# A change to a kernel

A Trainium2 kernel in raw Bass. Each change is traced through the code before it is run; then its result is given, and at the end why.

## The inputs

From the reference program:

~~~python
kernel_name = 'mk_conv_seq_d4_conv_nhwc768_r4_56dfe1'
~~~

The reference program's inputs, by name, type and shape:

~~~text
x: float32 [8, 16, 16, 192]
L0_conv_n1_w: float32 [192]
L0_conv_n1_b: float32 [192]
L0_conv_qkv_w: float32 [192, 576]
L0_conv_qkv_b: float32 [576]
L0_conv_proj_w: float32 [192, 192]
L0_conv_proj_b: float32 [192]
L0_conv_rel_pos_h: float32 [27, 16]
L0_conv_rel_pos_w: float32 [27, 16]
L0_conv_n2_w: float32 [192]
L0_conv_n2_b: float32 [192]
L0_conv_lin1_w: float32 [192, 768]
L0_conv_lin1_b: float32 [768]
L0_conv_lin2_w: float32 [768, 192]
L0_conv_lin2_b: float32 [192]
L1_conv_ln1_g: float32 [192]
L1_conv_ln1_b: float32 [192]
L1_conv_qkv_w: float32 [192, 576]
L1_conv_qkv_b: float32 [576]
L1_conv_proj_w: float32 [192, 192]
L1_conv_proj_b: float32 [192]
L1_conv_rel_pos_h: float32 [27, 16]
L1_conv_rel_pos_w: float32 [27, 16]
L1_conv_ln2_g: float32 [192]
L1_conv_ln2_b: float32 [192]
L1_conv_mlp_w1: float32 [192, 768]
L1_conv_mlp_b1: float32 [768]
L1_conv_mlp_w2: float32 [768, 192]
L1_conv_mlp_b2: float32 [192]
L2_conv_w1r: float32 [8, 24, 24]
L2_conv_w1i: float32 [8, 24, 24]
L2_conv_b1r: float32 [8, 24]
L2_conv_b1i: float32 [8, 24]
L2_conv_w2r: float32 [8, 24, 24]
L2_conv_w2i: float32 [8, 24, 24]
L2_conv_b2r: float32 [8, 24]
L2_conv_b2i: float32 [8, 24]
L3_conv_w1: float32 [2, 8, 24, 24]
L3_conv_b1: float32 [2, 8, 24]
L3_conv_w2: float32 [2, 8, 24, 24]
L3_conv_b2: float32 [2, 8, 24]
~~~

## The kernel

This version passes the check below. Parts that the changes do not touch are left out, as marked.

~~~python
import concourse.bass as bass
from concourse import mybir
from contextlib import ExitStack
F32 = mybir.dt.float32
F32R = mybir.dt.float32r
BF16 = mybir.dt.bfloat16
ALU = mybir.AluOpType
ACT = mybir.ActivationFunctionType
AX = mybir.AxisListType
B, HH, WW, C = 8, 16, 16, 192
PAIRS = B // 2
WS = 14
NH, HD = 12, 16
HALF = WS // 2 * WS
WIN = WS * WS
CUT = 2 * (HH * WW - WIN)
TOK = 2 * HH * WW
TILES = 5
SIZE = [HALF] * 4 + [CUT]
START = [HALF * t for t in range(5)]
KEYS = [HALF] * 4 + [CUT + 1]
G = C // 96
HG = NH // G
KSLOT = 4 * HD
RW = 2 * WS
QSLOT = KSLOT + 2 * RW
RT = 2 * WS - 1
UROW = 2 * RT * NH
MLP = 4 * C
MC = MLP // 128
QSCALE = HD ** -0.5
EPS = [1e-5, 1e-6]
BIG = -1.0e30
QUAD = 4
QUADS = NH // QUAD
CK = CUT + 2
CLASSES = 128
FREQ = HH * (WW // 2 + 1)
FC = FREQ // 2
LAMBDA = 0.01
FWD = [1.0 / 16, 1.0]
INV = [1.0 / 16, 1.0 / 256]
def unit_order():
    order = []
    for k in range(2 * QUADS):
        heads = [(k // QUADS, QUAD * (k % QUADS) + e) for e in range(QUAD)]
        cut = [(None, 2 * k - 2), (None, 2 * k - 1)] if 1 <= k <= QUADS else []
        order += heads[:1] + cut[:1] + heads[1:2] + cut[1:] + heads[2:]
    return order
SEQ = unit_order()
STEPS = len(SEQ)
SLOTS = [(j, part) for j, (a, _) in enumerate(SEQ) for part in (("full",) if a is not None else ("pad", "cut"))]
S_BANKS = (0, 1, 6, 7)
OUT_BANKS = (4, 5)
def slot(j, part):
    return SLOTS.index((j, part))
def quad(j):
    a, h = SEQ[j]
    if a is not None:
        k = QUADS * a + h // QUAD
        return k % 2, h % QUAD == 0, h % QUAD == QUAD - 1
    return h // 2 % 2, h % 2 == 0, h % 2 == 1
OUT_UNITS = [j for j in range(STEPS) if quad(j)[2]]
def free_output(j):
    mine = [n for n, u in enumerate(OUT_UNITS) if u < j and quad(u)[0] == quad(j)[0]]
    return mine[-1] + 1 if mine else 0
def build(nc, d):
    with ExitStack() as ctx:
        def sb(name, shape):
            return ctx.enter_context(nc.sbuf_tensor(name, shape, F32))
        def sem(name):
            return ctx.enter_context(nc.semaphore(name))
        bank = [ctx.enter_context(nc.psum_tensor(f"bank{i}", [128, 512], F32)) for i in range(8)]
# ... lines 74 to 80 left out
def attention_loop(nc, d, bank, setup, preset, weights, ident, half_pow):
    with ExitStack() as ctx:
        def sb(name, shape, dtype=F32):
            return ctx.enter_context(nc.sbuf_tensor(name, shape, dtype))
        def sem(name):
            return ctx.enter_context(nc.semaphore(name))
# ... lines 87 to 94 left out
        affine = [sb(f"affine{l}", [96, 4, G]) for l in range(2)]
        q_class = sb("q_class", [CLASSES, CUT], BF16)
        cut_mask = sb("cut_mask", [CLASSES, 2 * CK], BF16)
        pad_mask = sb("pad_mask", [CLASSES, 2 * WIN], BF16)
        pad_keys = sb("pad_keys", [QSLOT, WIN], F32R)
        x_in = sb("x_in", [128, TILES, C])
# ... lines 101 to 113 left out
        QT = 3
# ... lines 115 to 126 left out
        PS = 4
# ... lines 128 to 135 left out
        names = ("x_loaded moments_ready rstd_ready veps_ready xn_ready xT_done xT_lo xT_hi q_done q_copied "
                 "qT_done qT_lo qT_hi dist_done dist_lo dist_hi dist_stored kv_done kv_hi kv_lo kT_done k_even "
                 "k_odd q_hi q_placed rel_placed qaug_done qaug_act qaug_dve scores_done max_ready exp_done "
                 "inv_ready probs_ready probsT_done probsT_hi probsT_lo pv_done oT_ready proj_done base_ready "
                 "mid_ready midb_ready up_done gelu_done down_done out_ready stored order_dve").split()
        S = {n: sem(n) for n in names}
        rel_loaded = [sem(f"rel_loaded{t}") for t in range(TILES)]
        PER = dict(moments_ready=10, veps_ready=10, rstd_ready=10, xn_ready=10, xT_done=2, xT_lo=2, xT_hi=2,
                   q_done=5, q_copied=5, qT_done=1, qT_lo=1, qT_hi=1, dist_done=10, dist_lo=5, dist_hi=5,
                   dist_stored=80, kv_done=5, kv_hi=5, kv_lo=5, kT_done=10, k_even=10, k_odd=10, q_hi=5, q_placed=5,
                   rel_placed=5, qaug_done=15, qaug_act=8, qaug_dve=7, scores_done=len(SLOTS), max_ready=STEPS,
                   exp_done=STEPS, inv_ready=STEPS, probs_ready=STEPS, probsT_done=STEPS, probsT_hi=STEPS,
                   probsT_lo=STEPS, pv_done=STEPS, oT_ready=len(OUT_UNITS), proj_done=5, base_ready=1, mid_ready=5,
                   midb_ready=1, up_done=6, gelu_done=6, down_done=5, out_ready=5, order_dve=39)
        block = ctx.enter_context(nc.Block())
        def need(eng, name, n, k):
            eng.wait_ge(S[name], n * PER[name] + k)
        def v_parts(t):
            v = v_pad[0:KEYS[t], t, :, :].rearrange("p h s -> p (h s)")
            return [bass.AP(v.tensor, v.offset + HD * z, [v.ap[0], [QUAD * 128, QUADS], [128 + 32, QUAD], [1, HD]])
                    for z in range(2)]
        SETUP = 16 * (13 * 2 + 5)
        @block.sync
        def _(sp):
            def load(dst, src):
                sp.dma_start(dst, src).then_inc(setup, 16)
            def load_x(i):
                sp.dma_start(x_in[0:HALF, 0:4, :],
                             d["x"][i, 0:4 * HALF, :].rearrange("(t n) c -> n t c", t=4)).then_inc(S["x_loaded"], 16)
                sp.dma_start(x_in[0:CUT, 4, :], d["x"][i, 4 * HALF:TOK, :]).then_inc(S["x_loaded"], 16)
            load_x(0)
            load(ident[:, :], d["ident"])
            load(stage[:, 0:CUT], d["q_class"])
            load(stage[:, CUT:CUT + 2 * CK], d["cut_mask"])
            load(stage[:, CUT + 2 * CK:CUT + 2 * CK + 2 * WIN], d["pad_mask"])
            load(stage[KSLOT:QSLOT, 1024:1024 + TOK + 2], d["onehot"])
            for l in range(2):
# ... lines 173 to 186 left out
            U, UO = d["dist"].tensor, UROW * TOK
            def gather(t, l, part, dims, first, at, count):
                src = bass.AP(U, l * UO + first, dims + [[1, WS * NH]])
                sp.dma_start(rel[at:at + count, t, part * WS * NH:(part + 1) * WS * NH], src)\
                    .then_inc(rel_loaded[t], 16)
            with sp.Fori(0, PAIRS) as i:
                for l in range(2):
# ... lines 194 to 200 left out
                    R, D = UROW, NH
# ... lines 202 to 237 left out
        def _(pool):
# ... lines 239 to 251 left out
            def rsqrt(n, l, k):
                for t in range(TILES):
                    c = 5 * (k - 1) + t + 1
                    need(pool, "moments_ready", n, c)
                    g.tensor_tensor(veps[:, t:t + 1], moments[:, t, 1:2], eps[:, l, 0:1], ALU.add)\
                        .then_inc(S["veps_ready"], 1)
                    need(pool, "veps_ready", n, c)
                    g.tensor_tensor(rstd[:, t:t + 1], veps[:, t:t + 1], half_pow[:, 0:1], ALU.pow)\
                        .then_inc(S["rstd_ready"], 1)
            def normalise(n, j):
                need(pool, "inv_ready", n, j + 1)
                rows, k, m, step = (HALF, 2, WIN, WIN) if SEQ[j][0] is not None else (CUT, 2, CUT + 1, CK)
                p = probs[0:rows, j % PS, 0:k * step].rearrange("p (k m) -> p k m", k=k)[:, :, 0:m]
                g.tensor_tensor(p, p, inv_sum[0:rows, j % PS, 0:k].unsqueeze(2).to_broadcast([rows, k, m]),
                                ALU.mult).then_inc(S["probs_ready"], 1)
            def add_bias(dst, src, b):
                g.tensor_tensor(dst[0:HALF, 0:4, :], src[0:HALF, 0:4, :],
                                b[0:HALF, :].unsqueeze(1).to_broadcast([HALF, 4, C]), ALU.add)
                return g.tensor_tensor(dst[0:CUT, 4, :], src[0:CUT, 4, :], b[0:CUT, :], ALU.add)
# ... lines 271 to 285 left out
            with pool.Fori(0, PAIRS) as i:
                for l in range(2):
# ... lines 288 to 293 left out
                    for t in range(TILES):
                        place_q(n, t)
                    for j in range(STEPS):
                        normalise(n, j)
                    rsqrt(n, l, 2)
# ... lines 299 to 301 left out
        def _(dve):
# ... lines 303 to 308 left out
            dve.wait_ge(preset, PRESETS)
            v.tensor_copy(q_class[:, :], stage[:, 0:CUT]).then_inc(weights, 1)
            v.tensor_copy(cut_mask[:, :], stage[:, CUT:CUT + 2 * CK]).then_inc(weights, 1)
            v.tensor_copy(pad_mask[:, :], stage[:, CUT + 2 * CK:CUT + 2 * CK + 2 * WIN]).then_inc(weights, 1)
            hot = stage[KSLOT:QSLOT, 1024:1024 + TOK + 2]
            v.tensor_copy(pad_keys[KSLOT:QSLOT, :], hot[:, 0:WIN]).then_inc(weights, 1)
# ... lines 315 to 318 left out
            def after(n, ins):
                chain[0] += 1
                ins.then_inc(S["order_dve"], 1)
                need(dve, "order_dve", n, chain[0])
# ... lines 323 to 335 left out
            def normal(n, src, k, t):
                need(dve, "moments_ready", n, 5 * (k - 1) + t + 1)
                need(dve, "rstd_ready", n, 5 * (k - 1) + t + 1)
                v.tensor_scalar(xn[0:SIZE[t], t, :], src[0:SIZE[t], t, :], moments[0:SIZE[t], t, 0:1],
                                rstd[0:SIZE[t], t:t + 1], ALU.subtract, ALU.mult).then_inc(S["xn_ready"], 1)
            def attend(n, j):
                a, h = SEQ[j]
                sl = j % PS
                if a is not None:
                    k = slot(j, "full")
                    need(dve, "scores_done", n, k + 1)
                    v.tensor_reduce(neg_max[0:HALF, sl, 0:2], bank[S_BANKS[k % 4]][0:HALF, 0:2 * WIN]
                                    .rearrange("p (r m) -> p r m", r=2), AX.X, ALU.max,
                                    negate=True).then_inc(S["max_ready"], 1)
                    return
                k = slot(j, "pad")
                need(dve, "scores_done", n, k + 1)
                v.tensor_reduce(neg_pad[:, :], bank[S_BANKS[k % 4]][0:CUT, 0:2 * WIN]
                                .rearrange("p (r m) -> p r m", r=2), AX.X, ALU.max, negate=True)
                k = slot(j, "cut")
                need(dve, "scores_done", n, k + 1)
                s = bank[S_BANKS[k % 4]][0:CUT, 0:2 * CK].rearrange("p (e m) -> p e m", e=2)
                after(n, v.tensor_reduce(neg_real[:, :], s[:, :, 0:CUT], AX.X, ALU.max, negate=True))
                after(n, v.tensor_tensor(neg_pad[:, :], neg_pad[:, :], s[:, :, CUT], ALU.subtract))
                after(n, v.tensor_tensor(neg_max[0:CUT, sl, :], neg_real[:, :], neg_pad[:, :], ALU.min))
                v.tensor_tensor(pad_bias[:, sl, :], s[:, :, CUT], neg_max[0:CUT, sl, :], ALU.add)\
                    .then_inc(S["max_ready"], 1)
            def invert(n, j):
                sl = j % PS
                need(dve, "exp_done", n, j + 1)
                rows = HALF if SEQ[j][0] is not None else CUT
                if SEQ[j][0] is None:
                    mass = probs[0:CUT, sl, 0:2 * CK].rearrange("p (e m) -> p e m", e=2)[:, :, CUT]
                    after(n, v.tensor_tensor(row_sum[0:CUT, sl, :], row_sum[0:CUT, sl, :], mass, ALU.add))
                v.reciprocal(inv_sum[0:rows, sl, :], row_sum[0:rows, sl, :]).then_inc(S["inv_ready"], 1)
            def probsT_low(n, j):
                need(dve, "probsT_hi", n, j + 1)
                rows, m = (HALF, 4 * HALF) if SEQ[j][0] is not None else (CUT + 1, 2 * CUT)
                v.tensor_tensor(probsT[0:rows, j % 2, 1, 0:m], bank[2 + j % 2][0:rows, 0:m],
                                probsT[0:rows, j % 2, 0, 0:m].bitcast(F32), ALU.subtract)\
                    .then_inc(S["probsT_lo"], 1)
            def copy_odd(n, t):
                for b in range(2):
                    need(dve, "kT_done", n, 2 * t + b + 1)
                    v.tensor_copy(k_aug[0:KSLOT, 6 * b + 1:6 * b + 6:2, START[t]:START[t] + KEYS[t]],
                                  bank[6 + b][KSLOT:128, 0:3 * KEYS[t]].rearrange("p (k m) -> p k m", k=3))\
                        .then_inc(S["k_odd"], 1)
            def place_rel(n, t):
                dve.wait_ge(rel_loaded[t], n * (32 if t < 4 else 192) + (32 if t < 4 else 192))
                if t >= QT:
                    need(dve, "qaug_done", n, 3 * (t - QT) + 3)
                q = q_tok[0:SIZE[t], t % QT, :].rearrange("p (h s) -> p h s", s=QSLOT)
                src = rel[0:SIZE[t], t, :].rearrange("p (r h) -> p h r", h=NH)
                after(n, v.tensor_copy(q[:, :, KSLOT:KSLOT + RW], src))
                v.tensor_tensor(q[:, :, KSLOT + RW:QSLOT], src, q[:, :, KSLOT:KSLOT + RW].bitcast(F32), ALU.subtract)\
                    .then_inc(S["rel_placed"], 1)
            def copy_qaug(n, t):
                for b in range(3):
                    c = 3 * t + b
                    if c % 2:
                        need(dve, "qaug_done", n, c + 1)
                        v.tensor_copy(q_aug[:, 4 * b:4 * b + 4, START[t]:START[t] + SIZE[t]],
                                      bank[4 + c % 4][0:QSLOT, 0:4 * SIZE[t]].rearrange("p (k m) -> p k m", k=4))\
                            .then_inc(S["qaug_dve"], 1)
            with dve.Fori(0, PAIRS) as i:
                for l in range(2):
# ... lines 402 to 411 left out
                    v.tensor_copy(qT[:, 0, :], bank[0][0:96, :]).then_inc(S["qT_lo"], 1)
                    for t in range(TILES):
                        need(dve, "dist_done", n, 2 * t + 1)
                        v.tensor_copy(dist[0:SIZE[t], t, :].rearrange("p (r h) -> p r h", h=NH)[:, :, 0:HG],
                                      bank[2 + 2 * t % 4][0:SIZE[t], 0:2 * RT * HG]
                                      .rearrange("p (r h) -> p r h", h=HG)).then_inc(S["dist_lo"], 1)
                    for t in range(TILES):
                        need(dve, "kv_hi", n, t + 1)
                        k = k_tok[0:KEYS[t], t % 2, :].rearrange("p (h d z c) -> p h d z c", d=2, z=2, c=HD)
                        src = bank[t % 2][0:KEYS[t], 0:C].rearrange("p (h c) -> p h c", c=HD)
                        wide = [KEYS[t], NH, 2, HD]
                        v.tensor_tensor(k[:, :, :, 1, :], src.unsqueeze(2).to_broadcast(wide),
                                        k[:, :, :, 0, :].bitcast(F32), ALU.subtract)
                        hi, lo = v_parts(t)
                        v.tensor_tensor(lo, bank[t % 2][0:KEYS[t], C:2 * C].rearrange("p (q e c) -> p q e c", e=QUAD, c=HD),
                                        hi.bitcast(F32), ALU.subtract).then_inc(S["kv_lo"], 1)
                        if t >= 1:
                            copy_odd(n, t - 1)
                    copy_odd(n, TILES - 1)
                    for t in range(TILES):
                        if t >= QT:
                            copy_qaug(n, t - QT)
                        place_rel(n, t)
                    for t in range(TILES - QT, TILES):
                        copy_qaug(n, t)
                    for j in range(STEPS + 3):
                        if j < STEPS:
                            attend(n, j)
                        if 1 <= j <= STEPS:
                            invert(n, j - 1)
                        if j >= 3:
                            probsT_low(n, j - 3)
                    def add_attention(t):
                        need(dve, "proj_done", n, t + 1)
                        v.tensor_tensor(x_mid[l][0:SIZE[t], t, :], bank[2 + t % 2][0:SIZE[t], 0:C],
                                        x_mid[l][0:SIZE[t], t, :], ALU.add).then_inc(S["mid_ready"], 1)
                    need(dve, "base_ready", n, 1)
                    residual_norm(n, x_mid[l], 2, ("mid_ready", n), add_attention)
                    need(dve, "xT_done", n, 2)
                    v.tensor_scalar(xT[0:96, 0, 0:TOK], bank[0][0:96, :], affine[l][:, 2, 0:1], affine[l][:, 3, 0:1],
                                    ALU.mult, ALU.add).then_inc(S["xT_lo"], 1)
                    need(dve, "midb_ready", n, 1)
                    def add_mlp(t):
                        need(dve, "down_done", n, t + 1)
                        v.tensor_tensor(x_mid[l][0:SIZE[t], t, :], bank[2 + t % 4][0:SIZE[t], 0:C],
                                        x_mid[l][0:SIZE[t], t, :], ALU.add).then_inc(S["out_ready"], 1)
                    assert chain[0] == PER["order_dve"], chain[0]
                    if l == 0:
                        chain[0] = 0
                        residual_norm(n + 1, x_mid[0], 1, ("out_ready", n), add_mlp)
                    else:
                        for t in range(TILES):
                            add_mlp(t)
                        need(dve, "out_ready", n, 5)
        @block.scalar
        def _(act):
            s = nc.scalar
            act.wait_ge(setup, SETUP)
            act.wait_ge(preset, PRESETS)
            act.wait_ge(weights, WEIGHTS)
            def exps(n, j):
                a, h = SEQ[j]
                sl = j % PS
                need(act, "max_ready", n, j + 1)
                if j >= PS:
                    need(act, "probsT_done", n, j - PS + 1)
                if a is not None:
                    b = bank[S_BANKS[slot(j, "full") % 4]]
                    for r in range(2):
                        last = s.activation(probs[0:HALF, sl, r * WIN:(r + 1) * WIN], b[0:HALF, r * WIN:(r + 1) * WIN],
                                            ACT.Exp, bias=neg_max[0:HALF, sl, r:r + 1],
                                            accum_out=row_sum[0:HALF, sl, r:r + 1])
                else:
                    b = bank[S_BANKS[slot(j, "cut") % 4]]
                    for e in range(2):
                        s.activation(probs[0:CUT, sl, e * CK:e * CK + CUT], b[0:CUT, e * CK:e * CK + CUT], ACT.Exp,
                                     bias=neg_max[0:CUT, sl, e:e + 1], accum_out=row_sum[0:CUT, sl, e:e + 1])
                    for e in range(2):
                        b = bank[S_BANKS[slot(j, "pad") % 4]][0:CUT, WIN * e:WIN * e + WIN]
                        last = s.activation(b, b, ACT.Exp, bias=pad_bias[:, sl, e:e + 1],
                                            accum_out=probs[0:CUT, sl, e * CK + CUT:e * CK + CUT + 1])
                last.then_inc(S["exp_done"], 1)
            def copy_even(n, t):
                for b in range(2):
                    need(act, "kT_done", n, 2 * t + b + 1)
                    s.activation(k_aug[0:KSLOT, 6 * b:6 * b + 5:2, START[t]:START[t] + KEYS[t]],
                                 bank[6 + b][0:KSLOT, 0:3 * KEYS[t]].rearrange("p (k m) -> p k m", k=3),
                                 ACT.Copy).then_inc(S["k_even"], 1)
            def probsT_high(n, j):
                need(act, "probsT_done", n, j + 1)
                if j >= 2:
                    need(act, "pv_done", n, j - 1)
                rows, m = (HALF, 4 * HALF) if SEQ[j][0] is not None else (CUT + 1, 2 * CUT)
                s.activation(probsT[0:rows, j % 2, 0, 0:m], bank[2 + j % 2][0:rows, 0:m], ACT.Copy)\
                    .then_inc(S["probsT_hi"], 1)
            def copy_oT(n, j):
                need(act, "pv_done", n, j + 1)
                a, h = SEQ[j]
                b = bank[OUT_BANKS[quad(j)[0]]]
                if a is not None:
                    s.activation(oT[:, h // QUAD, WIN * a:WIN * a + WIN], b[:, 0:WIN], ACT.Copy)\
                        .then_inc(S["oT_ready"], 1)
                else:
                    s.activation(oT[:, h // 2, 4 * HALF:TOK], b[:, 0:CUT], ACT.Copy).then_inc(S["oT_ready"], 1)
            with act.Fori(0, PAIRS) as i:
                for l in range(2):
                    n = 2 * i + l
                    need(act, "xT_done", n, 1)
                    s.activation(xT[0:96, 1, 0:TOK], bank[1][0:96, :], ACT.Identity, bias=affine[l][:, 1, 1:2],
                                 scale=affine[l][:, 0, 1:2]).then_inc(S["xT_hi"], 1)
                    for t in range(TILES):
                        need(act, "q_done", n, t + 1)
                        s.activation(q_flat[0:SIZE[t], t, :], bank[4 + t % 2][0:SIZE[t], 0:C], ACT.Copy)\
                            .then_inc(S["q_copied"], 1)
                    need(act, "qT_done", n, 1)
                    s.activation(qT[:, 1, :], bank[1][0:96, :], ACT.Copy).then_inc(S["qT_hi"], 1)
                    for t in range(TILES):
                        need(act, "dist_done", n, 2 * t + 2)
                        s.activation(dist[0:SIZE[t], t, :].rearrange("p (r h) -> p r h", h=NH)[:, :, HG:NH],
                                     bank[2 + (2 * t + 1) % 4][0:SIZE[t], 0:2 * RT * HG]
                                     .rearrange("p (r h) -> p r h", h=HG), ACT.Copy).then_inc(S["dist_hi"], 1)
                    for t in range(TILES):
                        need(act, "kv_done", n, t + 1)
                        if t >= 2:
                            need(act, "kT_done", n, 2 * t - 2)
                        k = k_tok[0:KEYS[t], t % 2, :].rearrange("p (h d z c) -> p h d z c", d=2, z=2, c=HD)
                        src = bank[t % 2][0:KEYS[t], 0:C].rearrange("p (h c) -> p h c", c=HD)
                        s.activation(k[:, :, :, 0, :], src.unsqueeze(2).to_broadcast([KEYS[t], NH, 2, HD]), ACT.Copy)
                        s.activation(v_parts(t)[0], bank[t % 2][0:KEYS[t], C:2 * C]
                                     .rearrange("p (q e c) -> p q e c", e=QUAD, c=HD), ACT.Copy)\
                            .then_inc(S["kv_hi"], 1)
                        if t >= 1:
                            copy_even(n, t - 1)
                    copy_even(n, TILES - 1)
                    for c in range(0, 3 * TILES, 2):
                        t, b = c // 3, c % 3
                        need(act, "qaug_done", n, c + 1)
                        s.activation(q_aug[:, 4 * b:4 * b + 4, START[t]:START[t] + SIZE[t]],
                                     bank[4 + c % 4][0:QSLOT, 0:4 * SIZE[t]].rearrange("p (k m) -> p k m", k=4),
                                     ACT.Copy).then_inc(S["qaug_act"], 1)
                    for j in range(STEPS + 5):
                        if 3 <= j < STEPS + 3:
                            probsT_high(n, j - 3)
                        if j - 5 in OUT_UNITS:
                            copy_oT(n, j - 5)
                        if j < STEPS:
                            exps(n, j)
                    need(act, "xT_done", n, 2)
                    s.activation(xT[0:96, 1, 0:TOK], bank[1][0:96, :], ACT.Identity, bias=affine[l][:, 3, 1:2],
                                 scale=affine[l][:, 2, 1:2]).then_inc(S["xT_hi"], 1)
                    for f in range(MC):
                        need(act, "up_done", n, f + 1)
                        s.activation(hidden[:, f, :], bank[4 + f % 4][:, :], ACT.Gelu, bias=b_up[l][:, f:f + 1])\
                            .then_inc(S["gelu_done"], 1)
        @block.tensor
        def _(pe):
            t_ = nc.tensor
            pe.wait_ge(setup, SETUP)
            pe.wait_ge(preset, PRESETS)
            pe.wait_ge(weights, WEIGHTS)
            def transpose_xn(n, k):
                for t in range(TILES):
                    need(pe, "xn_ready", n, 5 * (k - 1) + t + 1)
                    for gg in range(G):
                        last = t_.transpose(bank[gg][0:96, START[t]:START[t] + SIZE[t]],
                                            xn[0:SIZE[t], t, 96 * gg:96 * gg + 96], ident[0:SIZE[t], 0:SIZE[t]])
                last.then_inc(S["xT_done"], 1)
                need(pe, "xT_lo", n, k)
                need(pe, "xT_hi", n, k)
            def scores(n, k):
                j, part = SLOTS[k]
                a, h = SEQ[j]
                b = bank[S_BANKS[k % 4]]
                if k >= 4:
                    need(pe, "exp_done", n, SLOTS[k - 4][0] + 1)
                if part == "full":
                    for r in range(2):
                        last = t_.matmul(b[0:HALF, r * WIN:(r + 1) * WIN],
                                         q_aug[:, h, START[2 * a + r]:START[2 * a + r] + HALF],
                                         k_aug[:, h, WIN * a:WIN * a + WIN], start=True, stop=True)
                else:
                    m, keys, mask = (CK, None, cut_mask) if part == "cut" else (WIN, pad_keys, pad_mask)
                    t_.matmul(b[0:CUT, 0:2 * m], q_class[:, :], mask[:, :], start=True, stop=False)
                    for e in range(2):
                        hh = 2 * h + e
                        key = k_aug[:, hh, 4 * HALF:TOK + 2] if keys is None else keys[:, :]
                        last = t_.matmul(b[0:CUT, e * m:(e + 1) * m], q_aug[:, hh, 4 * HALF:TOK], key,
                                         start=False, stop=(e == 1))
                last.then_inc(S["scores_done"], 1)
            def transpose_probs(n, j):
                need(pe, "probs_ready", n, j + 1)
                if j >= 2:
                    need(pe, "probsT_lo", n, j - 1)
                o = bank[2 + j % 2]
                if SEQ[j][0] is not None:
                    for kk in range(2):
                        for r in range(2):
                            last = t_.transpose(o[0:HALF, (2 * kk + r) * HALF:(2 * kk + r + 1) * HALF],
                                                probs[0:HALF, j % PS, r * WIN + kk * HALF:r * WIN + (kk + 1) * HALF],
                                                ident[0:HALF, 0:HALF])
                else:
                    for e in range(2):
                        last = t_.transpose(o[0:CUT + 1, e * CUT:(e + 1) * CUT],
                                            probs[0:CUT, j % PS, e * CK:e * CK + CUT + 1], ident[0:CUT, 0:CUT])
                last.then_inc(S["probsT_done"], 1)
            def values(n, j):
                a, h = SEQ[j]
                b, opens, closes = quad(j)
                b = bank[OUT_BANKS[b]]
                need(pe, "probsT_lo", n, j + 1)
                if opens and free_output(j):
                    need(pe, "oT_ready", n, free_output(j))
                if a is not None:
                    for kk in range(2):
                        for z in range(2):
                            last = t_.matmul(b[:, 0:WIN], v_pad[0:HALF, 2 * a + kk, h, :],
                                             probsT[0:HALF, j % 2, z, kk * WIN:(kk + 1) * WIN],
                                             start=(opens and kk == 0 and z == 0), stop=(closes and kk == 1 and z == 1))
                else:
                    for e in range(2):
                        for z in range(2):
                            last = t_.matmul(b[:, 0:CUT], v_pad[0:CUT + 1, 4, 2 * h + e, :],
                                             probsT[0:CUT + 1, j % 2, z, e * CUT:(e + 1) * CUT],
                                             start=(opens and e == 0 and z == 0),
                                             stop=(closes and e == 1 and z == 1))
                last.then_inc(S["pv_done"], 1)
            with pe.Fori(0, PAIRS) as i:
                for l in range(2):
                    n = 2 * i + l
                    transpose_xn(n, 1)
                    for t in range(TILES):
                        if t >= 2:
                            need(pe, "q_copied", n, t - 1)
                        for gg in range(G):
                            rows = 97 - gg
                            last = t_.matmul(bank[4 + t % 2][0:SIZE[t], 0:C],
                                             xT[0:rows, gg, START[t]:START[t] + SIZE[t]],
                                             w_qkv[l][0:rows, gg, 0:C], start=(gg == 0), stop=(gg == 1))
                        last.then_inc(S["q_done"], 1)
                    for t in range(TILES):
                        need(pe, "q_copied", n, t + 1)
                        for gg in range(G):
                            last = t_.transpose(bank[gg][0:96, START[t]:START[t] + SIZE[t]],
                                                q_flat[0:SIZE[t], t, 96 * gg:96 * gg + 96],
                                                ident[0:SIZE[t], 0:SIZE[t]])
                    last.then_inc(S["qT_done"], 1)
                    need(pe, "qT_lo", n, 1)
                    need(pe, "qT_hi", n, 1)
                    for t in range(TILES):
                        for gg in range(G):
                            if t >= 2:
                                need(pe, ["dist_lo", "dist_hi"][gg], n, t - 1)
                            t_.matmul(bank[2 + (2 * t + gg) % 4][0:SIZE[t], 0:2 * RT * HG],
                                      qT[:, gg, START[t]:START[t] + SIZE[t]], w_rel[l][:, :], start=True, stop=True)\
                                .then_inc(S["dist_done"], 1)
                    def transpose_k(t):
                        need(pe, "kv_lo", n, t + 1)
                        for b in range(2):
                            if t >= 1:
                                need(pe, "k_even", n, 2 * t + b - 1)
                                need(pe, "k_odd", n, 2 * t + b - 1)
                            for p in range(3):
                                last = t_.transpose(bank[6 + b][:, p * KEYS[t]:(p + 1) * KEYS[t]],
                                                    k_tok[0:KEYS[t], t % 2, 128 * (3 * b + p):128 * (3 * b + p) + 128]
                                                    .bitcast(F32), ident[0:KEYS[t], 0:KEYS[t]])
                            last.then_inc(S["kT_done"], 1)
                    for t in range(TILES):
                        if t >= 2:
                            need(pe, "kv_lo", n, t - 1)
                        for gg in range(G):
                            rows = 97 - gg
                            last = t_.matmul(bank[t % 2][0:KEYS[t], 0:2 * C],
                                             xT[0:rows, gg, START[t]:START[t] + KEYS[t]],
                                             w_qkv[l][0:rows, gg, C:3 * C], start=(gg == 0), stop=(gg == 1))
                        last.then_inc(S["kv_done"], 1)
                        if t >= 1:
                            transpose_k(t - 1)
                    transpose_k(TILES - 1)
                    need(pe, "k_even", n, 10)
                    need(pe, "k_odd", n, 10)
                    for c in range(3 * TILES):
                        t, b = c // 3, c % 3
                        need(pe, "rel_placed", n, t + 1)
                        need(pe, "q_placed", n, t + 1)
                        if c >= 4:
                            need(pe, ["qaug_act", "qaug_dve"][c % 2], n, (c - 4) // 2 + 1)
                        for e in range(4):
                            at = (4 * b + e) * QSLOT
                            last = t_.transpose(bank[4 + c % 4][0:QSLOT, e * SIZE[t]:(e + 1) * SIZE[t]],
                                                q_tok[0:SIZE[t], t % QT, at:at + QSLOT].bitcast(F32),
                                                ident[0:SIZE[t], 0:SIZE[t]])
                        last.then_inc(S["qaug_done"], 1)
                    need(pe, "qaug_act", n, 8)
                    need(pe, "qaug_dve", n, 7)
                    need(pe, "dist_lo", n, 5)
                    need(pe, "dist_hi", n, 5)
                    k = 0
                    for j in range(STEPS + 4):
                        while k < len(SLOTS) and SLOTS[k][0] == j:
                            scores(n, k)
                            k += 1
                        if 3 <= j < STEPS + 3:
                            transpose_probs(n, j - 3)
                        if j >= 4:
                            values(n, j - 4)
                    need(pe, "oT_ready", n, len(OUT_UNITS))
                    for t in range(TILES):
                        if t >= 2:
                            need(pe, "mid_ready", n, t - 1)
                        for gg in range(QUADS):
                            last = t_.matmul(bank[2 + t % 2][0:SIZE[t], 0:C], oT[:, gg, START[t]:START[t] + SIZE[t]],
                                             w_proj[l][:, gg, :], start=(gg == 0), stop=(gg == QUADS - 1))
                        last.then_inc(S["proj_done"], 1)
                    transpose_xn(n, 2)
                    for f in range(MC):
                        if f >= 4:
                            need(pe, "gelu_done", n, f - 3)
                        for gg in range(G):
                            last = t_.matmul(bank[4 + f % 4][:, :], w_up[l][:, gg, 128 * f:128 * f + 128],
                                             xT[0:96, gg, 0:TOK], start=(gg == 0), stop=(gg == 1))
                        last.then_inc(S["up_done"], 1)
                    for t in range(TILES):
                        if t >= 4:
                            need(pe, "out_ready", n, t - 3)
                        for f in range(MC):
                            if t == 0:
                                need(pe, "gelu_done", n, f + 1)
                            last = t_.matmul(bank[2 + t % 4][0:SIZE[t], 0:C], hidden[:, f, START[t]:START[t] + SIZE[t]],
                                             w_down[l][:, f, :], start=(f == 0), stop=(f == MC - 1))
                        last.then_inc(S["down_done"], 1)
PRESETS = 4 + 2 + 4
WEIGHTS = 4 + 5
def fourier_loop(nc, d, bank):
    with ExitStack() as ctx:
        def sb(name, shape):
            return ctx.enter_context(nc.sbuf_tensor(name, shape, F32))
        def sem(name):
            return ctx.enter_context(nc.semaphore(name))
        fwd = sb("fwd", [128, 2, 2 * FREQ])
        inv = sb("inv", [FC, 4, 2 * 128])
        w1 = [sb(f"w1_{l}", [96, G, 3, 96]) for l in range(2)]
        w2 = [sb(f"w2_{l}", [97, G, 3, 96]) for l in range(2)]
        b1 = [sb(f"b1_{l}", [96, 2, G]) for l in range(2)]
        y_in = sb("y_in", [128, 4, C])
        y_mid = sb("y_mid", [128, 4, C])
        y_out = sb("y_out", [128, 4, C])
        xf = sb("xf", [96, G, 2, 2, FREQ])
        o1 = sb("o1", [97, G, 2, 2, FREQ])
        seed = sb("f_seed", [1, 1])
        clamp = sb("clamp", [FC, 4, G * 2 * 96])
        o2 = sb("o2", [FC, 4, 2, C])
        setup = sem("f_setup")
        preset = sem("f_preset")
        names = ("f_loaded fwd_done xf_a xf_b mix1_done relu_done mix2_done clamped o2_ready inv_done y_ready "
                 "f_stored").split()
        S = {n: sem(n) for n in names}
        PER = dict(fwd_done=4, xf_a=2, xf_b=2, mix1_done=4, relu_done=4, mix2_done=4, clamped=4, o2_ready=4,
                   inv_done=4, y_ready=4)
        SETUP = 16 * (2 + 2 * 10)
        def need(eng, name, n, k):
            eng.wait_ge(S[name], n * PER[name] + k)
        block = ctx.enter_context(nc.Block())
        @block.sync
        def _(sp):
            def load(dst, src):
                sp.dma_start(dst, src).then_inc(setup, 16)
            sp.dma_start(y_in[:, :, :], d["mid"][0:2].rearrange("a h w c -> (a h w) c")
                         .rearrange("(t p) c -> p t c", p=128)).then_inc(S["f_loaded"], 16)
            load(fwd[:, :, :], d["fwd"].rearrange("(k p) f -> p k f", p=128))
            load(inv[:, :, :], d["inv"].rearrange("(k p) t -> p k t", p=FC))
            for l in range(2):
                for r in range(2):
                    load(w1[l][:, :, r, :], d["fw1"][l, r].rearrange("g p e -> p g e"))
                    load(w2[l][0:96, :, 1 + r, :], d["fw2"][l, r].rearrange("g p e -> p g e"))
                    load(b1[l][:, r, :], d["fb1"][l, r])
                load(w2[l][96:97, :, 1, :], d["fb2"][l, 0:1].rearrange("o (g e) -> o g e", g=G))
                load(w2[l][96:97, :, 2, :], d["fb2"][l, 1:2].rearrange("o (g e) -> o g e", g=G))
                load(w1[l][:, :, 2, :], d["fw1"][l, 1].rearrange("g p e -> p g e"))
                load(w2[l][0:96, :, 0, :], d["fw2"][l, 1].rearrange("g p e -> p g e"))
            sp.dma_start(seed[:, :], d["ident"][0:1, 0:1]).then_inc(S["f_stored"], 16)
            def store(i):
                need(sp, "y_ready", 2 * i + 1, 4)
                sp.dma_start(d["out"][bass.ds(2 * i, 2)].rearrange("a h w c -> (a h w) c")
                             .rearrange("(t p) c -> p t c", p=128), y_out[:, :, :]).then_inc(S["f_stored"], 16)
            with sp.Fori(0, PAIRS - 1) as i:
                need(sp, "y_ready", 2 * i, 4)
                sp.dma_start(y_in[:, :, :], d["mid"][bass.ds(2 * i + 2, 2)].rearrange("a h w c -> (a h w) c")
                             .rearrange("(t p) c -> p t c", p=128)).then_inc(S["f_loaded"], 16)
                store(i)
            store(PAIRS - 1)
            sp.wait_ge(S["f_stored"], 16 + 16 * PAIRS)
            sp.wait_ge(S["f_loaded"], 16 * PAIRS)
        @block.gpsimd
        def _(pool):
            pool.wait_ge(setup, SETUP)
            for l in range(2):
                nc.gpsimd.tensor_scalar(w1[l][:, :, 2, :], w1[l][:, :, 2, :], -1.0, None, ALU.mult)\
                    .then_inc(preset, 1)
                nc.gpsimd.tensor_scalar(w2[l][0:96, :, 0, :], w2[l][0:96, :, 0, :], -1.0, None, ALU.mult)\
                    .then_inc(preset, 1)
        def xf_view(gg, a):
            return xf[:, gg, :, a, :]
        @block.vector
        def _(dve):
            v = nc.vector
            v.memset(o1[96:97, :, :, :, :], 1.0).then_inc(preset, 1)
            dve.wait_ge(preset, 5)
            with dve.Fori(0, PAIRS) as i:
                for l in range(2):
                    n = 2 * i + l
                    for gg in range(G):
                        need(dve, "fwd_done", n, 2 * gg + 1)
                        v.tensor_scalar(xf_view(gg, 0), bank[2 * gg][0:96, 0:2 * FREQ]
                                        .rearrange("p (r f) -> p r f", r=2), FWD[l], None, ALU.mult)\
                            .then_inc(S["xf_a"], 1)
                    for k in range(4):
                        need(dve, "mix2_done", n, k + 1)
                        v.tensor_scalar(clamp[:, k, :], bank[k][0:FC, 0:4 * 96], -LAMBDA, LAMBDA, ALU.max, ALU.min)\
                            .then_inc(S["clamped"], 1)
                        need(dve, "clamped", n, k + 1)
                        v.tensor_tensor(o2[:, k, :, :].rearrange("p r (g e) -> p g r e", g=G),
                                        bank[k][0:FC, 0:4 * 96].rearrange("p (g r e) -> p g r e", g=G, r=2),
                                        clamp[:, k, :].rearrange("p (g r e) -> p g r e", g=G, r=2), ALU.subtract)\
                            .then_inc(S["o2_ready"], 1)
                    if l == 1:
                        dve.wait_ge(S["f_stored"], 16 * i + 16)
                    src, dst = (y_in, y_mid) if l == 0 else (y_mid, y_out)
                    for t in range(4):
                        need(dve, "inv_done", n, t + 1)
                        v.scalar_tensor_tensor(out=dst[:, t, :], in0=bank[4 + t][:, 0:C], scalar=INV[l],
                                               in1=src[:, t, :], op0=ALU.mult, op1=ALU.add)\
                            .then_inc(S["y_ready"], 1)
        @block.scalar
        def _(act):
            s = nc.scalar
            act.wait_ge(preset, 5)
            with act.Fori(0, PAIRS) as i:
                for l in range(2):
                    n = 2 * i + l
                    for gg in range(G):
                        need(act, "fwd_done", n, 2 * gg + 2)
                        s.activation(xf_view(gg, 1), bank[2 * gg + 1][0:96, 0:2 * FREQ]
                                     .rearrange("p (r f) -> p r f", r=2), ACT.Copy, scale=FWD[l])\
                            .then_inc(S["xf_b"], 1)
                    for k in range(4):
                        gg, r = k // 2, k % 2
                        need(act, "mix1_done", n, k + 1)
                        s.activation(o1[0:96, gg, r, :, :].rearrange("p a f -> p (a f)"),
                                     bank[4 + k][0:96, 0:2 * FREQ], ACT.Relu, bias=b1[l][:, r, gg:gg + 1])\
                            .then_inc(S["relu_done"], 1)
        @block.tensor
        def _(pe):
            t_ = nc.tensor
            pe.wait_ge(preset, 5)
            with pe.Fori(0, PAIRS) as i:
                for l in range(2):
                    n = 2 * i + l
                    if l == 0:
                        pe.wait_ge(S["f_loaded"], 16 * i + 16)
                    else:
                        need(pe, "y_ready", 2 * i, 4)
                    src = y_in if l == 0 else y_mid
                    for gg in range(G):
                        for a in range(2):
                            for k in range(2):
                                last = t_.matmul(bank[2 * gg + a][0:96, 0:2 * FREQ],
                                                 src[:, 2 * a + k, 96 * gg:96 * gg + 96], fwd[:, k, :],
                                                 start=(k == 0), stop=(k == 1))
                            last.then_inc(S["fwd_done"], 1)
                    for gg in range(G):
                        need(pe, "xf_a", n, gg + 1)
                        need(pe, "xf_b", n, gg + 1)
                        for r in range(2):
                            for z in range(2):
                                w = (0 if z == 0 else 2) if r == 0 else (1 if z == 0 else 0)
                                last = t_.matmul(bank[4 + 2 * gg + r][0:96, 0:2 * FREQ], w1[l][:, gg, w, :],
                                                 xf[:, gg, z, :, :].rearrange("p a f -> p (a f)"),
                                                 start=(z == 0), stop=(z == 1))
                            last.then_inc(S["mix1_done"], 1)
                    for a in range(2):
                        for c in range(2):
                            for gg in range(G):
                                if a == 0 and c == 0:
                                    need(pe, "relu_done", n, 2 * gg + 2)
                                lo = a * FREQ + c * FC
                                for z in range(2):
                                    rows = 97 - z
                                    rhs = w2[l][0:rows, gg, 1:3, :] if z == 0 else w2[l][0:96, gg, 0:2, :]
                                    last = t_.matmul(bank[2 * a + c][0:FC, 192 * gg:192 * gg + 192],
                                                     o1[0:rows, gg, z, :, :].rearrange("p a f -> p (a f)")[:, lo:lo + FC],
                                                     rhs.rearrange("p r e -> p (r e)"), start=(z == 0), stop=(z == 1))
                            last.then_inc(S["mix2_done"], 1)
                    for a in range(2):
                        for hf in range(2):
                            need(pe, "o2_ready", n, 2 * a + 2)
                            for c in range(2):
                                for z in range(2):
                                    last = t_.matmul(bank[4 + 2 * a + hf][:, 0:C],
                                                     inv[:, 2 * c + z, 128 * hf:128 * hf + 128], o2[:, 2 * a + c, z, :],
                                                     start=(c == 0 and z == 0), stop=(c == 1 and z == 1))
                            last.then_inc(S["inv_done"], 1)
def kernel(**inputs):
# ... lines 914 to 916 left out
    def get(name):
        return np.asarray(inputs[name])
# ... lines 919 to 928 left out
    def rel_blocks(name):
        out = np.zeros((96, 2, RT, HG), np.float32)
        for axis, part in enumerate("hw"):
            r = get(f"{name}_rel_pos_{part}")[::-1]
            for h in range(HG):
                out[HD * h:HD * h + HD, axis, :, h] = r.T
        return out.reshape(96, 2 * RT * HG)
    def blocks(w):
        out = np.zeros((G, 96, 96), np.float32)
        for b in range(8):
            s = slice(24 * (b % 4), 24 * (b % 4) + 24)
            out[b // 4, s, s] = w[b]
        return out
# ... lines 942 to 950 left out
    classes = np.unique(window)
    q_class = np.zeros((CLASSES, CUT), np.float32)
    q_class[:len(classes)] = classes[:, None] == window[None]
    cut_mask = np.zeros((CLASSES, 2, CK), np.float32)
    cut_mask[:len(classes), :, :CUT] = np.where(classes[:, None] == window[None], 0, BIG)[:, None]
    ky, kx = np.arange(WIN) // WS, np.arange(WIN) % WS
    real_y = ky[None] + WS * (classes // 2 % 2)[:, None] < HH
    real_x = kx[None] + WS * (classes % 2)[:, None] < WW
    pad_mask = np.zeros((CLASSES, 2, WIN), np.float32)
    pad_mask[:len(classes)] = np.where(real_y & real_x, BIG, 0)[:, None]
    cut_mask, pad_mask = cut_mask.reshape(CLASSES, 2 * CK), pad_mask.reshape(CLASSES, 2 * WIN)
    th, tw = np.arange(256) // WW, np.arange(256) % WW
    kh, kw = np.arange(FREQ) // 9, np.arange(FREQ) % 9
# ... lines 964 to 968 left out
    L = ("L0_conv", "L1_conv")
    both = {
        "ln1_w": ("n1_w", "ln1_g"), "ln1_b": ("n1_b", "ln1_b"), "ln2_w": ("n2_w", "ln2_g"), "ln2_b": ("n2_b", "ln2_b"),
        "qkv_w": ("qkv_w",) * 2, "qkv_b": ("qkv_b",) * 2, "proj_w": ("proj_w",) * 2, "proj_b": ("proj_b",) * 2,
        "up_w": ("lin1_w", "mlp_w1"), "up_b": ("lin1_b", "mlp_b1"),
        "down_w": ("lin2_w", "mlp_w2"), "down_b": ("lin2_b", "mlp_b2"),
    }
# ... lines 976 to 991 left out
    arrays["fb1"] = arrays["fb1"].reshape(2, 2, G, 96).transpose(0, 1, 3, 2)
    arrays.update(ident=np.eye(128, dtype=np.float32), onehot=onehot, q_class=q_class, cut_mask=cut_mask, pad_mask=pad_mask,
                  fwd=fwd, inv=inv)
    arrays = {k: np.ascontiguousarray(a) for k, a in arrays.items()}
    nc = bacc.Bacc("TRN2", target_bir_lowering=False, num_devices=1)
    d = {k: nc.dram_tensor(f"in_{k}", a.shape, F32, kind="ExternalInput").ap() for k, a in arrays.items()}
    d["dist"] = nc.dram_tensor("distances", (2, TOK, UROW), F32, kind="Internal").ap()
    d["mid"] = nc.dram_tensor("between_loops", (B, HH, WW, C), F32, kind="Internal").ap()
    d["out"] = nc.dram_tensor("out", (B, HH, WW, C), F32, kind="ExternalOutput").ap()
# ... lines 1001 to 1004 left out
~~~

## The check

Each version is built for the chip and then run in the instruction-level simulator with its race detector on. The run must end, and the outputs must be finite and agree with the reference within bounds. A version can fail by a data race, a semaphore race, a deadlock, NaN or inf, wrong values, a read of memory that it has not written, or a refusal by the build. The simulator fills memory that was never written with NaN and refuses most reads of bytes that still belong to an earlier tile.

## Change 1, to the kernel above

~~~diff
--- before.py
+++ after.py
@@ -599,10 +599,12 @@
                                          start=False, stop=(e == 1))
                 last.then_inc(S["scores_done"], 1)
             def transpose_probs(n, j):
-                need(pe, "probs_ready", n, j + 1)
                 if j >= 2:
                     need(pe, "probsT_lo", n, j - 1)
                 o = bank[2 + j % 2]
+                for _ in range(4):
+                    t_.matmul(o[0:CUT, 0:392], q_class[:, :], pad_mask[:, 0:392], start=True, stop=True)
+                need(pe, "probs_ready", n, j + 1)
                 if SEQ[j][0] is not None:
                     for kk in range(2):
                         for r in range(2):
~~~

### Trace

1. The diff has one hunk, in `transpose_probs`. It moves `need(pe, "probs_ready", n, j + 1)` below the `probsT_lo` wait and `o = bank[2 + j % 2]`. It also adds four matmuls into `o[0:CUT, 0:392]` from `q_class` and `pad_mask`, with start and stop both set. Bank 2 or 3 is touched, along with the semaphores `probs_ready` and `probsT_lo`. No increment is added.

2. Shapes. CUT = 2*(256-196) = 120 and WIN = 196, so 2*WIN = 392. The stationary operand `q_class[:, :]` is [128, 120] BF16 and the moving operand `pad_mask[:, 0:392]` is [128, 392] BF16. Both contract over 128 classes. The output is [120, 392] fp32, 1568 bytes of a 2048-byte bank. `scores` already forms this product for the pad part with m = WIN. The operands are legal: SBUF inputs of one dtype, PSUM fp32 output.

3. Who writes the operands? DVE does `v.tensor_copy(q_class[:, :], ...)` and `v.tensor_copy(pad_mask[:, :], ...)`, each with `.then_inc(weights, 1)`. PE executes `pe.wait_ge(weights, WEIGHTS)` before its loop, with WEIGHTS = 9 covering them. The printed lines show no later write to either tensor.

4. Does the earlier write to `o` overtake a reader, now that `probs_ready` no longer precedes it? Start with j = 0 and 1, where no `probsT_lo` wait exists. Bank 2 and bank 3 last held dist products. With t = 4, gg = 0 the bank is 2 + 8%4 = 2, and gg = 1 gives 3. DVE reads the gg = 0 results and increments `dist_lo`; ACT reads the gg = 1 results and increments `dist_hi`. Before the step loop PE runs `need(pe, "dist_lo", n, 5)` and `need(pe, "dist_hi", n, 5)`, so all ten reads are finished. The K section uses banks 0, 1, 6, 7 and the q_aug section 4 to 7. Nothing printed reads 2 or 3 in between, so the first two trips close.

5. Middle trip, j = 10, bank 2. The previous occupant is unit 8. Its readers are ACT's `probsT_high(n, 8)` and DVE's `probsT_low(n, 8)`. PE waits for `probsT_lo` >= 30n + 9, the increment of unit 8. DVE issued that instruction only after `need(dve, "probsT_hi", n, 9)`, so ACT's read of bank 2 is complete too. This wait stands above the new matmuls. Unit 9's readers may be active, but they are on bank 3.

6. Last trip, j = 29 (SEQ has 24 full and 6 cut units, 30 in all), bank 3. The wait is 30n + 28, the increment of unit 27, in bank 3. The same chain holds. The following projection begins with start=True in bank 2 for t = 0, after `need(pe, "oT_ready", n, len(OUT_UNITS))`; that comes after `values(n, 29)`, which waits for `probsT_lo` of unit 29. The new matmuls of unit 29 precede its transposes in PE order, so those waits cover them.

7. Can leftover matmul data, including -1e30, reach a reader? For a full unit the four transposes fill rows 0:98, columns (2kk+r)*98 up to 392, and readers take [0:98, 0:392]. For a cut unit the two transposes fill rows 0:121, columns 0:240, and readers take [0:121, 0:240]. Everything read is rewritten. Both readers follow `probsT_done`, incremented by the last transpose. The Trainium skill's TensorE page states that matmuls complete in program order, so the transposes land after the dummy matmuls.

8. Do set `has_written` bits make a transpose add? The skill's PSUM page says bits span quadrant by column, and 120 rows touch all four quadrants. The transpose's own flag is not printed at the call. In the version before the change, though, unit 0's first transpose already meets bits left by the dist product of t = 4, gg = 0 in the same columns 0:98 of bank 2, while correct probabilities need an overwrite. The bit state met is thus no new case. No accumulation group is open in banks 2 or 3 here; the values groups live in 4 and 5.

9. Does swapping the waits make a cycle? PE formerly needed both conditions before its first transpose, and still does. `probs_ready` for j depends on exps, max and scores of j, issued earlier on PE. The dummy matmuls signal nothing. No semaphore count changes, `last` is still bound by a transpose, and `probs` is still read only after `probs_ready`.

10. Values are finite: each q_class column selects at most one class, giving 0 or about -1e30. The partly omitted `attend` and `build` do not bear on these lines as printed.

11. No fault found. The riskiest access is the early write to bank 2 + j%2. It is closed by `need(pe, "probsT_lo", n, j - 1)` for j >= 2 and by the `dist_lo`/`dist_hi` waits for j = 0, 1. The forecast is that the version passes, the added work serving to keep the PE clock busy.

Verdict before the run: it passes the check (chance of passing: 95 in 100).

### Result

The version passed the check.

## Why change 1 passed

A near version failed with a data race:

~~~text
PsumBankConflict: PSUM bank conflict (core 0): Activation READ(bank2) and the earlier PE WRITE(bank2) both use PSUM bank 2, partitions 0-31, and nothing orders them: the earlier instruction is PE instruction #156 and engine Activation is only synchronized with PE instructions through #152.
Prior Instruction I-3502 :  PE Matmult out=[dt.float32@bank2_set+392:[[512, 120], [1, 120]]] in=[dt.bfloat16@pad_mask_set:[[392, 128], [1, 120]], dt.bfloat16@q_class_set:[[120, 128], [1, 120]]] start_tensor_calc=True stop_tensor_calc=True tile_size=(128, 128) tile_position=(0, 0) 
[cut]
~~~

From that version to this one:

~~~diff
--- before.py
+++ after.py
@@ -600,8 +600,10 @@
                 last.then_inc(S["scores_done"], 1)
             def transpose_probs(n, j):
-                need(pe, "probs_ready", n, j + 1)
                 if j >= 2:
                     need(pe, "probsT_lo", n, j - 1)
                 o = bank[2 + j % 2]
+                for _ in range(4):
+                    t_.matmul(o[0:CUT, 0:392], q_class[:, :], pad_mask[:, 0:392], start=True, stop=True)
+                need(pe, "probs_ready", n, j + 1)
                 if SEQ[j][0] is not None:
                     for kk in range(2):
@@ -715,6 +717,4 @@
                         if j >= 4:
                             values(n, j - 4)
-                        for _ in range(4):
-                            if 3 <= j < STEPS + 3: t_.matmul(bank[2 + (j - 3) % 2][0:CUT, 392:512], q_class[:, :], pad_mask[:, 0:120], start=True, stop=True)
                     need(pe, "oT_ready", n, len(OUT_UNITS))
                     for t in range(TILES):
~~~

The change holds because the four added matmuls into `o` sit between two orders.

Before them, for unit 2 onward, PE runs `need(pe, "probsT_lo", n, j - 1)`. DVE raises `probsT_lo` for unit j-2 only after waiting on `probsT_hi`, so both readers of that bank have finished. For units 0 and 1 the waits on `dist_lo` and `dist_hi` for 5, ahead of the step loop, do the same.

After them come the transposes, whose last one raises `probsT_done`. ACT waits for it in `probsT_high`; matmuls complete in program order (TensorE page), so that wait also covers the added ones, and the transposes rewrite every element read.

The near version put the four matmuls after `values(n, j - 4)`, behind the increment of `probsT_done` for unit j-3, in that unit's own bank. ACT's wait on it said nothing about them. The message shows this: Activation READ of bank 2 against PE #156, ACT synchronized only through #152. A gap of four fits the four trailing matmuls (likely). Writing columns 392:512, which nobody reads, gave no shelter.

The rule is the PSUM page's: two engines may not use one bank and quadrant at once, whatever the columns. The message applies it to partitions 0-31.

The trace in hindsight. The forecast was right. Steps 4, 5 and 6 decided it: the earlier readers of banks 2 and 3 finish before the added writes. Step 7 supplied the other half, that both readers follow the last transpose.

Recounted: 24 + 6 = 30 units; 30n + 9 at unit 10; 30n + 28 at unit 29; 392 * 4 = 1568 bytes; 98 rows by 392 columns and 121 by 240. Step 10 errs in calling `attend` partly omitted, since it is printed whole; the verdict does not rest on that.

Step 3 rests partly on left-out lines, since not all increments behind WEIGHTS = 9 are printed. Step 8 infers from the passing code that fp32 transposes overwrite; the run settles that in the simulator only. The chip was not run.

To carry over. When filler matmuls are added to a PSUM bank that another engine reads, check that they follow the wait for the bank's last reader and precede the increment the next reader waits on; disjoint columns of the bank do not help.
